# A change to a kernel

A Trainium2 kernel in raw Bass. Each change is traced through the code before it is run; then its result is given, and at the end why.

## The inputs

From the reference program:

~~~python
kernel_name = 'mk_perceiver_d1_seqx_r8_c2f74a'
~~~

The reference program's inputs, by name, type and shape:

~~~text
x: float32 [2, 32, 512]
ctx_4096: float32 [2, 512, 512]
fside_Bx32xSxS2_0: float32 [2, 32, 32, 512]
mask_BxSxS2_bk0: bool [2, 32, 512]
L0_xattn_Wq: float32 [512, 4096]
L0_xattn_Wk: float32 [512, 4096]
L0_xattn_Wv: float32 [512, 4096]
L0_xattn_Wo: float32 [4096, 512]
L0_attn_wq: float32 [512, 512]
L0_attn_bq: float32 [512]
L0_attn_wk: float32 [512, 512]
L0_attn_bk: float32 [512]
L0_attn_wv: float32 [512, 512]
L0_attn_bv: float32 [512]
L0_attn_wl: float32 [512, 512]
L0_attn_bl: float32 [512]
L0_ffn_w_gate: float32 [1376, 512]
L0_ffn_w_up: float32 [1376, 512]
L0_ffn_w_down: float32 [512, 1376]
~~~

## The kernel

This version passes the check below. Parts that the changes do not touch are left out, as marked.

~~~python
import concourse.bass as bass
from concourse import mybir
from contextlib import ExitStack
FP32 = mybir.dt.float32
BF16 = mybir.dt.bfloat16
INT32 = mybir.dt.int32
UINT8 = mybir.dt.uint8
ALU = mybir.AluOpType
ACT = mybir.ActivationFunctionType
AX = mybir.AxisListType
ABSMAX = bass.bass_isa.ReduceOp.absmax
MAX = bass.bass_isa.ReduceOp.max
P = 128
B, S, D = 2, 32, 512
KEYS = 512
ROWS = B * S
DH = 128
HG = 4
GROUPS = 32 // HG
DC = D // P
# ... lines 21 to 23 left out
INTER = 1376
HI = INTER // 2
IC = -(-HI // P)
ITAIL = HI - (IC - 1) * P
H_CUT = IC // 2 * P
HALF_D = D // 2
EPS = 1e-5
BIG = 1e30
RNE = 1.5 * 2.0 ** 23
QMAX = 127.0
RSQRT_SEED = float(0x5F3759DF - 2 ** 31)
def perceiver_layer(nc, x, wq, wk, wv, wo, ctx, fside, mask, awq, awk, awv, abq, abk, abv,
                    wgate, wup, wdown, wdown_tail, consts, out):
    stack = ExitStack()
    with stack:
        def sb(name, shape, dt=FP32):
            return stack.enter_context(nc.sbuf_tensor(name, shape, dt))
        def ps(name, shape, dt=FP32):
            return stack.enter_context(nc.psum_tensor(name, shape, dt))
        def sem(name):
            return stack.enter_context(nc.semaphore(name))
        def sems(name, n=2):
            return [sem(f"{name}{i}") for i in range(n)]
        W4 = HG * D
        wq_sb = [sb(f"wq_sb{s}", [P, W4]) for s in range(2)]
        wk_sb = [sb(f"wk_sb{s}", [P, W4]) for s in range(2)]
        wv_sb = [sb(f"wv_sb{s}", [P, W4]) for s in range(2)]
        wo_sb = [sb(f"wo_sb{s}", [P, W4]) for s in range(2)]
# ... lines 52 to 56 left out
        ident, fold, to_v, to_tok, swap = (const_sb[:, i, :] for i in range(5))
# ... lines 58 to 64 left out
        k_nat = sb("k_nat", [P, 2, D])
        k_T = sb("k_T", [P, B, DC, P])
        p_T = [sb(f"p_T{b}", [P, KC, P]) for b in range(B)]
        pv = sb("pv", [P, DC, HG, ROWS])
        pvf = pv[:, :, :, :].rearrange("p c h r -> p (c h r)")
        x_sb = pvf[:, 0:D]
        xn = pvf[:, D:2 * D]
# ... lines 72 to 77 left out
        bias_bc = [wo_sb[0][:, i * D:(i + 1) * D] for i in range(3)]
        stage = [sb(f"stage{s}", [P, 2 * IC * HALF_D]) for s in range(2)]
        mask_u8 = stage[1][:, 0:B * KEYS // 4].bitcast(UINT8).rearrange("p (b k) -> p b k", b=B)
        CW = -(-HI // 32) * 32
        chan_max = [sb(f"chan_max{s}", [P, CW]) for s in range(2)]
        chan_all = [sb(f"chan_all{s}", [P, CW]) for s in range(2)]
        chan_inv = sb("chan_inv", [P, CW // 32])
        gate_q = sb("gate_q", [P, DC, INTER], BF16)
        up_q = sb("up_q", [P, DC, INTER], BF16)
        down_q = sb("down_q", [P, 2, IC, D], BF16)
        gate_s = sb("gate_s", [P, HI])
        up_s = sb("up_s", [P, HI])
        down_s = sb("down_s", [P, HALF_D])
        q_scale = sb("q_scale", [P, 1])
        h_scale = sb("h_scale", [P, 1])
# ... lines 93 to 97 left out
        ps_s = ps("ps_s", [P, B, KEYS])
        ps_k = ps("ps_k", [P, 2, D])
        ps_v = ps("ps_v", [P, B, D])
        ps_qo = ps("ps_qo", [P, D])
        ps_out = ps("ps_out", [P, D])
        x_in, const_in, mask_in, ctx_in = (sem(n) for n in ("x_in", "const_in", "mask_in", "ctx_in"))
        ctx_low_in, side_low_in = sem("ctx_low_in"), sem("side_low_in")
# ... lines 105 to 111 stand in the diff
            sems(n) for n in ("k_nat_ready", "k_T_ready", "scores_ready", "p_T_ready", "pv_ready"))
        o_nat_ready, o_T_ready, out_added = sem("o_nat_ready"), sem("o_T_ready"), sem("out_added")
        q_nat_copied, q_T_copied = sem("q_nat_copied"), sem("q_T_copied")
        k_nat_copied, k_T_copied, p_T_copied, pv_copied = (
            sems(n) for n in ("k_nat_copied", "k_T_copied", "p_T_copied", "pv_copied"))
        o_nat_copied = sem("o_nat_copied")
        qo_emptied = sem("qo_emptied")
        maskadd_ready, side_ready = sem("maskadd_ready"), sem("side_ready")
        biased, max_ready, exp_done, inv_ready, scale_ready, probs_ready = (
            sems(n) for n in ("biased", "max_ready", "exp_done", "inv_ready", "scale_ready", "probs_ready"))
        live_ready, live_reduced, live_flag = sem("live_ready"), sem("live_reduced"), sem("live_flag")
        chan_max_ready, chan_all_ready, piece_done, tail_zeroed = (
# ... lines 124 to 130 stand in the diff
        ctx_flat = ctx_sb[:, :, :, :].rearrange("p b c d -> p (b c d)")
        ctxT_flat = ctxT_sb[:, :, :, :].rearrange("p b c d -> p (b c d)")
        w_half = k_nat[:, :, :].rearrange("p j d -> p (j d)")[:, 0:D]
        x1 = k_nat[:, :, :].rearrange("p j d -> p (j d)")[:, D:2 * D]
        xn2 = k_T[:, :, :, :].rearrange("p b c r -> p (b c r)")[:, 0:D]
        hT = k_T[:, :, :, :].rearrange("p b c r -> p (b c r)")[:, D:2 * D].rearrange("p (c m) -> p c m", c=DC)
        hT_v = p_T[0]
        xn2n = prob[1][:, 1, :]
        k_pad = ctx_flat[:, 0:1024].rearrange("p (h e) -> p h e", e=32)
        q_pad = ctx_flat[:, 1024:2048].rearrange("p (h e) -> p h e", e=32)
        k_flip = ctx_flat[:, 2048:3072].rearrange("p (h r) -> p h r", r=32)
        q_flip = ctx_flat[:, 3072:4096].rearrange("p (h r) -> p h r", r=32)
        k_diag = ctxT_flat[:, 0:2048].rearrange("p (i q t) -> p i q t", i=16, q=4)
# ... lines 144 to 148 left out
        e_sb = pvf[:, 512:1024].rearrange("p (n t) -> p n t", t=32)
        e_flip = prob[0][:, 0, :].rearrange("p (n h) -> p n h", h=32)
        ctx_nat = prob[0][:, 1, :].rearrange("p (d h) -> p d h", h=32)
        x2 = prob[1][:, 0, :]
        xn3 = prob[1][:, 1, :]
        head_max = sb("head_max", [P, 16])
        head_inv = sb("head_inv", [P, 16])
# ... lines 156 to 180 stand in the diff
            at = c % (H_CUT // P)
            return v[:, at, :] if c1 is None else v[:, at:at + c1 - c, :]
        def pv_of(b):
            dst = pv[:, :, :, b * S:(b + 1) * S].rearrange("p c h q -> p (c h) q")
            return dst, ps_v[:, b, :].rearrange("p (x q) -> p x q", q=S)
        block = stack.enter_context(nc.Block())
        def low_kept(eng):
            eng.wait_ge(live_flag, 1)
            return eng.value_load(live_int[0:1, 0:1], min_val=0, max_val=1)
        def either(eng, flag, part):
            with eng.If(flag):
                part(0)
            with eng.Else():
                part(LOW)
        def pieces_of(eng, i, part):
            for turn in range(3):
                with eng.If(i == turn):
                    part(2 * turn)
        @block.sync
        def _(sp):
            def group_of(w, g):
                return w[bass.ds(g, 1)].rearrange("o p n -> (o p) n")
            def load(dst, src, arrived):
                sp.dma_start(dst, src).then_inc(arrived, 16)
            def load_next_side(g, slot, k0):
                for b in range(B):
                    sp.wait_ge(p_T_ready[b], g)
                load_side(g + 1, slot, k0)
            def load_front(g, slot, between=lambda: None):
                sp.wait_ge(q_nat_ready, g + 1)
                load(wq_sb[slot][:, :], group_of(wq, g + 2), wq_in[slot])
                between()
                for j in range(2):
                    sp.wait_ge(k_nat_ready[j], g + 1)
                load(wk_sb[slot][:, :], group_of(wk, g + 2), wk_in[slot])
            def load_side(g, slot, k0, k1=KEYS, arrived=None):
                src = group_of(fside, g).rearrange("p (b k) -> p b k", b=B)
                load(prob[slot][:, :, k0:k1], src[:, :, k0:k1], arrived or fside_in[slot])
            def load_back(g, slot):
                sp.wait_ge(o_nat_ready, g)
                load(wv_sb[slot][:, :], group_of(wv, g + 1), wv_in[slot])
                sp.wait_ge(out_added, g)
                load(wo_sb[slot][:, :], group_of(wo, g + 1), wo_in[slot])
            def load_piece(n):
                s = n % 2
# ... lines 226 to 241 stand in the diff
                load(mask_u8[h * S:(h + 1) * S, :, :], mask, mask_in)
            load(wq_sb[0][:, :], group_of(wq, 0), wq_in[0])
            load(ctx_sb[:, :, KC - 1, :], ctx[:, :, KC - 1, :], ctx_in)
            load(wk_sb[0][:, :], group_of(wk, 0), wk_in[0])
            load_side(0, 0, LOW)
            load(wq_sb[1][:, :], group_of(wq, 1), wq_in[1])
            kept = low_kept(sp)
            def loads(k0):
                if k0 < LOW:
                    for b in range(B):
                        load(ctx_sb[:, b, 0:KC - 1, :], ctx[:, b, 0:KC - 1, :], ctx_low_in)
                    load_side(0, 0, 0, LOW, side_low_in)
                load(wk_sb[1][:, :], group_of(wk, 1), wk_in[1])
                load(wv_sb[0][:, :], group_of(wv, 0), wv_in[0])
                load(wo_sb[0][:, :], group_of(wo, 0), wo_in[0])
                load_front(0, 0)
                load_side(1, 1, k0)
                load(wv_sb[1][:, :], group_of(wv, 1), wv_in[1])
                load(wo_sb[1][:, :], group_of(wo, 1), wo_in[1])
                with sp.Fori(0, 2) as i:
                    load_next_side(2 * i + 1, 0, k0)
                    load_front(2 * i + 1, 1)
                    with sp.If(i == 0):
# ... lines 265 to 267 left out
                    def second_piece():
                        with sp.If(i == 0):
                            load_piece(1)
                    load_front(2 * i + 2, 0, second_piece)
                    with sp.If(i == 1):
# ... lines 273 to 280 left out
            either(sp, kept, loads)
            sp.wait_ge(q_nat_ready, GROUPS - 1)
            load(wq_sb[0][:, :], awk, wq_in[0])
            for j in range(2):
                sp.wait_ge(k_nat_ready[j], GROUPS - 1)
            load(wk_sb[0][:, :], awq, wk_in[0])
            load_piece(4)
            sp.wait_ge(o_nat_ready, GROUPS - 1)
            load(wv_sb[0][:, :], awv, wv_in[0])
            sp.wait_ge(out_added, GROUPS - 1)
            for i, a in enumerate((abk, abq, abv)):
                load(bias_bc[i], a.partition_broadcast(P), bias_in)
            load_piece(5)
            sp.wait_ge(T["y_done"], 1)
            for half in range(2):
                sp.dma_start(out[:, half * HALF_D:(half + 1) * HALF_D],
                             y_sb[half * ROWS:(half + 1) * ROWS, :]).then_inc(out_written, 16)
            sp.wait_ge(out_written, 32)
        @block.gpsimd
        def _(pool):
# ... lines 301 to 305 left out
            nc.gpsimd.tensor_scalar(maskadd[:, :, :], mask_u8[:, :, :], -1.0, BIG, ALU.add, ALU.mult).then_inc(maskadd_ready, 1)
            kept = low_kept(pool)
            pool.wait_ge(maskadd_ready, 1)
            def side(g, slot, turn, k0, first=False):
                pool.wait_ge(fside_in[slot], 16 * (turn + 1))
                if first and k0 < LOW:
                    pool.wait_ge(side_low_in, 16)
# ... lines 313 to 330 stand in the diff
                with pool.Fori(0, GROUPS // 2 - 1) as i:
                    with pool.If(i == 2):
                        divide(1)
                    side(2 * i + 2, 0, i + 1, k0)
                    with pool.If(i == 1):
                        channel_max(1)
                    with pool.If(i == 2):
                        channel_max(2)
                    side(2 * i + 3, 1, i + 1, k0)
                    with pool.If(i == 0):
# ... lines 341 to 347 stand in the diff
            nc.gpsimd.memset(ctx_flat[:, 0:2048], 0.0).then_inc(T["pads_zeroed"], 1)
            nc.gpsimd.memset(ctxT_flat[:, 0:3712], 0.0).then_inc(T["pads_zeroed"], 1)
            pool.wait_ge(T["pads_zeroed"], 2)
# ... lines 351 to 362 stand in the diff
        def _(act):
            act.dma_start(const_sb[:, :, :], consts).then_inc(const_in, 16)
            for h in range(2, HG):
                act.dma_start(mask_u8[h * S:(h + 1) * S, :, :], mask).then_inc(mask_in, 16)
            def copy(dst, src):
                return nc.scalar.activation(dst, src, ACT.Copy)
            act.wait_ge(const_in, 16)
            copy(ident_bf[:, :], ident).then_inc(ident_bf_ready, 1)
            act.wait_ge(xT_ready, 1)
            copy(xT[:, :, :], ps_qo[:, 0:DC * ROWS].rearrange("p (c r) -> p c r", c=DC)).then_inc(qo_emptied, 1)
            def copy_context_T(n):
                c = KC - 1 - n
                for b in range(B):
                    act.wait_ge(ctxT_ready[b], n + 1)
                    copy(ctxT_sb[:, b, :, c * P:(c + 1) * P], ps_s[:, b, :].rearrange("p (m k) -> p m k", m=DC))\
                        .then_inc(ctxT_copied[b], 1)
            def exponentials(g, slot, k0):
                for b in range(B):
                    act.wait_ge(max_ready[b], g + 1)
                    p = prob[slot][:, b, k0:KEYS]
                    nc.scalar.activation(p, p, ACT.Exp, bias=row_negmax[:, b:b + 1],
                                         accum_out=row_sum[:, b:b + 1]).then_inc(exp_done[b], 1)
            def copy_q(g):
                act.wait_ge(q_nat_ready, g + 1)
                nc.scalar.activation(q_nat[:, :], ps_qo[:, 0:2 * DH], ACT.Copy, scale=q_scale[:, :]).then_inc(q_nat_copied, 1)
            def copy_q_T(g):
                act.wait_ge(q_T_ready, g + 1)
                copy(q_T[:, :, :].rearrange("p j r -> p (j r)"), ps_qo[:, 0:2 * P]).then_inc(q_T_copied, 1)
            def copy_k(g):
                for j in range(2):
                    act.wait_ge(k_nat_ready[j], g + 1)
                    copy(k_nat[:, j, :], ps_k[:, j, :]).then_inc(k_nat_copied[j], 1)
            def copy_k_T(g):
                for j in range(2):
                    act.wait_ge(k_T_ready[j], g + 1)
                    copy(*k_T_halves(j)).then_inc(k_T_copied[j], 1)
            def step(g, slot, k0, front=True, following=True):
                c0 = k0 // P
                for b in range(B):
                    act.wait_ge(p_T_ready[b], g)
                    copy(p_T[b][:, c0:KC, :].rearrange("p c m -> p (c m)"), ps_s[:, b, k0:KEYS]).then_inc(p_T_copied[b], 1)
                if front:
                    copy_q_T(g)
                for b in range(B):
                    act.wait_ge(pv_ready[b], g)
                    copy(*pv_of(b)).then_inc(pv_copied[b], 1)
# ... lines 409 to 411 left out
                act.wait_ge(o_nat_ready, g)
                copy(o_nat[:, :], ps_qo[:, 0:2 * DH]).then_inc(o_nat_copied, 1)
                act.wait_ge(o_T_ready, g)
                copy(o_T[:, :, :].rearrange("p j r -> p (j r)"), ps_qo[:, 0:2 * P]).then_inc(qo_emptied, 1)
# ... lines 416 to 426 left out
            def main(k0):
                for n in range(1, KC - k0 // P):
                    copy_context_T(n)
                exponentials(0, 0, k0)
                copy_q(1)
                with act.Fori(0, GROUPS // 2 - 1) as i:
                    step(2 * i + 1, 1, k0)
                    step(2 * i + 2, 0, k0)
# ... lines 435 to 451 stand in the diff
            nc.scalar.activation(e_sb, e_sb, ACT.Exp, scale=HD ** -0.5).then_inc(T["head_exp"], 1)
            act.wait_ge(T["v_flipped"], 1)
# ... lines 454 to 459 stand in the diff
                .then_inc(T["xqT_copied"], 1)
            act.wait_ge(T["tok_perm"], 1)
            copy(x2_tok[:, :], ps_out[:, 0:HALF_D]).then_inc(T["x2_tok_copied"], 1)
            for n in range(2):
                at = slice(n * HI // 2, (n + 1) * HI // 2)
                act.wait_ge(T["gate_scaled"], n + 1)
                nc.scalar.activation(sig[:, at], g_act[:, at], ACT.Silu).then_inc(T["sig_ready"], 1)
            act.wait_ge(T["hqT_ready"], 1)
            copy(h_T[:, 0:H_CUT // P, :], hq_ps(0, H_CUT // P)).then_inc(T["hqT_copied"], 1)
        @block.vector
        def _(dve):
            v = nc.vector
            count = [0]
            def link(ins):
                count[0] += 1
                ins.then_inc(dve_step, 1)
                dve.wait_ge(dve_step, count[0])
            def centre(dst, src):
                link(v.bn_stats(ln_stats[:, :], src))
                link(v.bn_aggr(ln_mv[:, :], ln_stats[:, :]))
                return v.tensor_scalar(dst, src, ln_mv[:, 0:1], None, ALU.subtract)
            def inverse_deviation(y):
                a, u, y0 = (ln_y[:, i:i + 1] for i in range(3))
                v1, v2 = ln_v[:, 0:1], ln_v[:, 1:2]
                link(v.tensor_scalar(v1, ln_mv[:, 1:2], EPS, (16.0 / 3.0) ** 2, ALU.add, ALU.mult))
                v.tensor_scalar(v2, ln_mv[:, 1:2], EPS, 4.0, ALU.add, ALU.mult)
                link(v.tensor_scalar(ln_i[:, :], v1.bitcast(INT32), 1, None, ALU.logical_shift_right))
                link(v.tensor_scalar(y0.bitcast(INT32), ln_i[:, :], -1.0, RSQRT_SEED, ALU.mult, ALU.add))
                link(v.scalar_tensor_tensor(out=a, in0=y0, scalar=v1, in1=y0, op0=ALU.mult, op1=ALU.mult))
                link(v.scalar_tensor_tensor(out=u, in0=a, scalar=10.0 / 3.0, in1=a, op0=ALU.subtract, op1=ALU.mult))
# ... lines 490 to 503 stand in the diff
                blocks = CW if n < 4 else HALF_D
                allmax = chan_all[s][:, 0:width]
# ... lines 506 to 513 stand in the diff
                inv = chan_inv[:, 0:blocks // 32, None]
                v.reciprocal(inv, flip.rearrange("p (j k) -> p j k", k=32)[:, :, 0:1]).then_inc(scale_step, 1)
                dve.wait_ge(scale_step, 3 * n + 3)
# ... lines 517 to 537 stand in the diff
                    p = prob[slot][:, b, k0:KEYS]
                    dve.wait_ge(scores_ready[b], g + 1)
                    v.scalar_tensor_tensor(out=p, in0=ps_s[:, b, k0:KEYS], scalar=DH ** -0.5, in1=p,
                                           op0=ALU.mult, op1=ALU.add).then_inc(biased[b], 1)
                    dve.wait_ge(biased[b], g + 1)
                    v.tensor_reduce(row_negmax[:, b:b + 1], p, AX.X, ALU.max, negate=True).then_inc(max_ready[b], 1)
                for b in range(B):
# ... lines 545 to 548 left out
                    v.scalar_tensor_tensor(out=row_scale[:, b:b + 1], in0=row_negmax[:, b:b + 1], scalar=0.1 * BIG,
                                           in1=row_inv[:, b:b + 1], op0=ALU.is_lt, op1=ALU.mult)\
                        .then_inc(scale_ready[b], 1)
                    dve.wait_ge(scale_ready[b], g + 1)
                    v.tensor_scalar(p, p, row_scale[:, b:b + 1], None, ALU.mult).then_inc(probs_ready[b], 1)
            dve.wait_ge(mask_in, 16 * HG)
            v.tensor_reduce(live[:, :], mask_u8[:, :, 0:LOW], AX.XY, ALU.max).then_inc(live_ready, 1)
            dve.wait_ge(x_in, 16 * 2)
            centre(xn, x_sb).then_inc(xn_ready, 1)
            inverse_deviation(q_scale[:, :]).then_inc(q_scale_ready, 1)
            for s in range(2):
                link(v.memset(chan_all[s][:, HI:CW], 1.0))
            kept = low_kept(dve)
            def finish(n):
                piece_scale(n)
                if n % 2 == 0:
                    piece_divide(n)
                    piece_round(n)
            def main(k0):
                softmax(0, 0, k0)
                with dve.Fori(0, GROUPS // 2 - 1) as i:
                    softmax(2 * i + 1, 1, k0)
                    with dve.If(i == 1):
                        finish(0)
                        piece_max(1)
                    with dve.If(i == 2):
                        piece_round(1)
                        piece_max(2)
                    softmax(2 * i + 2, 0, k0)
                    with dve.If(i == 0):
                        piece_max(0)
                    with dve.If(i == 1):
                        piece_scale(1)
                    with dve.If(i == 2):
                        finish(2)
                softmax(GROUPS - 1, 1, k0)
            either(dve, kept, main)
            piece_max(3)
# ... lines 587 to 598 stand in the diff
                                              op0=ALU.mult, op1=ALU.add)
# ... lines 600 to 622 stand in the diff
            dve.wait_ge(T["head_exp"], 1)
            v.transpose(e_flip.rearrange("p n h -> p (n h)"), e_sb.rearrange("p n t -> p (n t)")).then_inc(T["e_flipped"], 1)
            dve.wait_ge(T["v_flipped"], 1)
            for c in (0, 1):
                v.tensor_copy(v_diag[32 * c:32 * c + 32, :, c, 0:HD],
                              v_flip[32 * c:32 * c + 32, :, 0:16].rearrange("p d n -> p n d")).then_inc(T["v_diag_ready"], 1)
            piece_scale(5)
            dve.wait_ge(T["ctx_ready"], 1)
            cx = ps_qo[:, 0:16 * VW].rearrange("p (n e) -> p n e", e=VW)
            link(v.reciprocal(head_inv[:, :, None], cx[:, :, HD:VW]))
            link(v.tensor_tensor(out=ctx_pad[:, :, 0:16].rearrange("p d n -> p n d"), in0=cx[:, :, 0:HD],
                                 in1=head_inv[:, :, None].broadcast_to([P, 16, HD]), op=ALU.mult))
            link(v.transpose(ctx_nat.rearrange("p d h -> p (d h)"), ctx_pad.rearrange("p d r -> p (d r)")))
            dve.wait_ge(T["x1_copied"], 1)
            link(v.tensor_tensor(out=x2.rearrange("p (h d) -> p h d", d=HD), in0=x1.rearrange("p (h d) -> p h d", d=HD),
                                 in1=ctx_nat.rearrange("p d h -> p h d"), op=ALU.add))
            amax, sx, inv, f_scale, q_step = (tok[:, i:i + 1] for i in (0, 1, 2, 8, 9))
            link(centre(xn3, x2))
            v.tensor_reduce(amax, xn3, AX.X, ALU.max, apply_absolute_value=True)
            link(inverse_deviation(f_scale))
            link(v.tensor_scalar(sx, amax, f_scale, 1.0 / QMAX, ALU.mult, ALU.mult))
            link(v.tensor_scalar(sx, sx, 1e-8, None, ALU.max))
            link(v.reciprocal(inv, sx))
            v.tensor_copy(tok[:, 3:4], sx).then_inc(T["sx_ready"], 1)
# ... lines 647 to 657 stand in the diff
                at = slice(n * HQ, (n + 1) * HQ)
                v.scalar_tensor_tensor(out=g_act[:, at], in0=ps_k[:, n, 0:HQ], scalar=tok[:, 4:5], in1=gate_s[:, at],
                                       op0=ALU.mult, op1=ALU.mult).then_inc(T["gate_scaled"], 1)
            for n in range(2):
                at = slice(n * HQ, (n + 1) * HQ)
                dve.wait_ge(T["sig_ready"], n + 1)
                link(v.tensor_tensor(out=u_act[:, at], in0=sig[:, at], in1=up_s[:, at], op=ALU.mult))
                dve.wait_ge(T["up_ready"], n + 1)
                link(v.scalar_tensor_tensor(out=h_act[:, at], in0=ps_v[:, n, 0:HQ], scalar=tok[:, 4:5], in1=u_act[:, at],
                                            op0=ALU.mult, op1=ALU.mult))
            hm, hs, hinv = tok[:, 5:6], tok[:, 6:7], tok[:, 7:8]
            v.tensor_reduce(hm, h_act, AX.X, ALU.max, apply_absolute_value=True).then_inc(T["h_max_ready"], 1)
            dve.wait_ge(T["h_swapped"], 1)
            link(v.tensor_tensor(out=hs, in0=ps_s[:, 0, 0:1], in1=hm, op=ALU.max))
            link(v.tensor_scalar(hs, hs, 1.0 / QMAX, 1e-8, ALU.mult, ALU.max))
            link(v.reciprocal(hinv, hs))
            parts = (slice(0, H_CUT), slice(H_CUT, HI))
            for at in parts:
                v.tensor_scalar(h_act[:, at], h_act[:, at], hinv, RNE, ALU.mult, ALU.add).then_inc(T["h_stepped"], 1)
            for n, at in enumerate(parts):
                dve.wait_ge(T["h_stepped"], n + 1)
                v.tensor_scalar(h_bf[:, at], h_act[:, at], RNE, None, ALU.subtract).then_inc(T["h_q_ready"], 1)
            dve.wait_ge(T["hqT_ready"], 2)
            v.tensor_copy(h_T[:, H_CUT // P:IC - 1, :], hq_ps(H_CUT // P, IC - 1)).then_inc(T["hqT_copied"], 1)
            v.tensor_copy(h_T[0:ITAIL, IC - 1, :], hq_ps(IC - 1)[0:ITAIL, :]).then_inc(T["hqT_copied"], 1)
            dve.wait_ge(T["y_ready"], 1)
            link(v.scalar_tensor_tensor(out=y_sb, in0=ps_out[:, 0:HALF_D], scalar=hs, in1=down_s[:, :],
                                        op0=ALU.mult, op1=ALU.mult))
            v.tensor_tensor(out=y_sb, in0=y_sb, in1=x2_tok[:, :], op=ALU.add).then_inc(T["y_done"], 1)
        @block.tensor
        def _(pe):
            mm = nc.tensor.matmul
            tr = nc.tensor.transpose
            def lo(half):
                return slice(half * ROWS, (half + 1) * ROWS)
            pe.wait_ge(const_in, 16)
            pe.wait_ge(x_in, 16 * 2)
            mm(ps_out[:, :], ident[0:ROWS, :], x_sb[0:ROWS, :], start=True, stop=True)
            pe.wait_ge(xn_ready, 1)
            for c in range(DC):
                last = tr(ps_qo[:, c * ROWS:(c + 1) * ROWS], xn[0:ROWS, c * P:(c + 1) * P], ident[0:ROWS, 0:ROWS])
            last.then_inc(xT_ready, 1)
            def queries(g, slot, turn):
                pe.wait_ge(wq_in[slot], 16 * (turn + 1))
# ... lines 702 to 711 left out
            def keys_side(g, slot, turn):
                pe.wait_ge(wk_in[slot], 16 * (turn + 1))
# ... lines 714 to 719 left out
            def keys_side_T(g):
                for j in range(2):
                    pe.wait_ge(k_nat_copied[j], g + 1)
                for m in range(DC):
                    for j in range(2):
                        at = (m % 2) * 2 * P + j * P
# ... lines 726 to 751 left out
            def values(g, slot, turn, j):
# ... lines 753 to 762 left out
                if j:
                    last.then_inc(o_nat_ready, 1)
# ... lines 765 to 769 left out
            def output(g, slot, turn, j):
# ... lines 771 to 777 left out
                if j:
                    last.then_inc(out_added, 1)
            def step(g, turn, slot, back_turn, k0, front=True, following=None):
# ... lines 781 to 797 left out
                if following is not None:
                    queries(g + 1, 1 - slot, following)
                output(*back, 1)
            def context_T(n):
                c = KC - 1 - n
                for b in range(B):
                    if n:
                        pe.wait_ge(ctxT_copied[b], n)
                    for m in range(DC):
                        last = tr(ps_s[:, b, m * P:(m + 1) * P], ctx_sb[:, b, c, m * P:(m + 1) * P], ident)
# ... lines 808 to 816 left out
            def main(k0):
# ... lines 818 to 826 left out
                with pe.Fori(0, GROUPS // 2 - 1) as i:
                    step(2 * i + 1, i, 1, i, k0, following=i + 1)
                    step(2 * i + 2, i + 1, 0, i, k0, following=i + 1)
                step(GROUPS - 1, GROUPS // 2 - 1, 1, GROUPS // 2 - 1, k0)
                step(GROUPS, None, 0, GROUPS // 2 - 1, k0, front=False)
            either(pe, kept, main)
            pe.wait_ge(T["half_copied"], 1)
# ... lines 834 to 853 stand in the diff
            pe.wait_ge(T["q_flipped"], 1)
            pe.wait_ge(T["k_diag_ready"], 4)
            for i in range(16):
                c = i % 4
                last = mm(ps_s[32 * c:32 * c + 32, 1, (i // 4) * P:(i // 4 + 1) * P], q_flip[:, :, i],
                          k_diag[:, i, :, :].rearrange("p q t -> p (q t)"), start=True, stop=True)
            last.then_inc(T["head_scores"], 1)
            project(wv_sb, hT_v, ps_v[:, 0, :], range(2, DC)).then_inc(T["v_ready"], 1)
            pe.wait_ge(T["e_flipped"], 1)
# ... lines 863 to 867 left out
            last.then_inc(T["ctx_ready"], 1)
            pe.wait_ge(T["sx_ready"], 1)
            for half in range(2):
                mm(ps_out[lo(half), 0:HALF_D], to_tok[:, lo(half)], x2[:, half * HALF_D:(half + 1) * HALF_D], start=True, stop=True)
            mm(ps_out[:, HALF_D:HALF_D + 1], to_tok, tok[:, 3:4], start=True, stop=True).then_inc(T["tok_perm"], 1)
            pe.wait_ge(T["xq_ready"], 1)
            pe.wait_ge(ident_bf_ready, 1)
            xq_ps = ps_s[:, 1, 0:256].bitcast(BF16)
            for c in range(DC):
                last = tr(xq_ps[:, c * P:(c + 1) * P], xq_bf[:, c * P:(c + 1) * P], ident_bf[:, :])
            last.then_inc(T["xqT_ready"], 1)
            pe.wait_ge(T["xqT_copied"], 1)
            HQ = HI // 2
            pe.wait_ge(piece_done, 4)
            for n in range(2):
                for w, dst, done in ((gate_q, ps_k, "gate_ready"), (up_q, ps_v, "up_ready")):
                    for c in range(DC):
                        for half in range(2):
                            at = half * HI + n * HQ
                            last = mm(dst[lo(half), n, 0:HQ], xq_T[:, c, :], w[:, c, at:at + HQ], start=c == 0, stop=c == DC - 1)
                    last.then_inc(T[done], 1)
            pe.wait_ge(T["h_max_ready"], 1)
            mm(ps_s[:, 0, 0:1], swap, tok[:, 5:6], start=True, stop=True).then_inc(T["h_swapped"], 1)
            for c in range(IC):
                n = P if c < IC - 1 else ITAIL
# ... lines 893 to 898 left out
            pe.wait_ge(piece_done, 6)
# ... lines 900 to 958 left out
~~~

## The check

Each version is built for the chip and then run in the instruction-level simulator with its race detector on. The run must end, and the outputs must be finite and agree with the reference within bounds. A version can fail by a data race, a semaphore race, a deadlock, NaN or inf, wrong values, a read of memory that it has not written, or a refusal by the build. The simulator fills memory that was never written with NaN and refuses most reads of bytes that still belong to an earlier tile. The race detector takes semaphore waits and drains, with what follows from them, as order. Queue order serves between TensorE's matmuls and transposes, except in the row-tile case below; on another engine it does not order a compute instruction's write after an earlier compute instruction's read, whatever the distance. It also counts as data races, when nothing orders them, two engines on one PSUM bank and 32-partition quadrant, reads included; two matmuls from different row tiles of one tiling mode into one bank and quadrant; and two Pool instructions in which different Q7 cores both read or both write the same 16 partitions, the cores being counted from each operand's start partition. A wait on an engine's compute instruction covers its earlier compute instructions. Most reads of SBUF or PSUM bytes last written under another tensor's name are refused, padding included.

## Change 1, to the kernel above

~~~diff
--- before.py
+++ after.py
@@ -105,7 +105,7 @@
         ctxT_ready, ctxT_copied = sems("ctxT_ready"), sems("ctxT_copied")
         wq_in, wk_in, wv_in, wo_in, fside_in = (sems(n) for n in ("wq_in", "wk_in", "wv_in", "wo_in", "fside_in"))
         bias_in = sem("bias_in")
-        stage_in = sems("stage_in")
+        stage_in, last_piece_in = sems("stage_in"), sems("last_piece_in")
         out_written = sem("out_written")
         xT_ready, q_nat_ready, q_T_ready = sem("xT_ready"), sem("q_nat_ready"), sem("q_T_ready")
         k_nat_ready, k_T_ready, scores_ready, p_T_ready, pv_ready = (
@@ -124,7 +124,8 @@
             sem(n) for n in ("chan_max_ready", "chan_all_ready", "piece_done", "tail_zeroed"))
         inv_filled, scaled_on_pool, scaled_on_dve, scale_step = (
             sem(n) for n in ("inv_filled", "scaled_on_pool", "scaled_on_dve", "scale_step"))
-        dve_step = sem("dve_step")
+        dve_step, act_step = sem("dve_step"), sem("act_step")
+        scales_copied = sem("scales_copied")
         xn_ready, q_scale_ready = sem("xn_ready"), sem("q_scale_ready")
         ident_bf_ready = sem("ident_bf_ready")
         t = {}
@@ -156,25 +157,46 @@
         tok = sb("tok", [P, 12])
         g_act, u_act = wq_sb[1][:, 0:HI], wq_sb[1][:, HI:2 * HI]
         sig, h_act = wk_sb[1][:, 0:HI], wk_sb[1][:, HI:2 * HI]
-        x2_tok, y_sb = wv_sb[1][:, 0:HALF_D], wv_sb[1][:, HALF_D:D]
-        xq_bf = wv_sb[1][:, D:D + D // 2].bitcast(BF16)
-        xq_T = wv_sb[1][:, 2 * D:2 * D + DC * ROWS // 2].bitcast(BF16).rearrange("p (c m) -> p c m", c=DC)
-        h_bf = wo_sb[1][:, 0:HI // 2].bitcast(BF16)
-        h_T = wo_sb[1][:, HI:HI + IC * P // 2].bitcast(BF16).rearrange("p (c m) -> p c m", c=IC)
+        xq_bf = wq_sb[1][:, 2 * HI:2 * HI + D // 2].bitcast(BF16)
+        at = 2 * HI + D // 2
+        xq_T = wq_sb[1][:, at:at + DC * ROWS // 2].bitcast(BF16).rearrange("p (c m) -> p c m", c=DC)
+        h_bf = wk_sb[1][:, 2 * HI:2 * HI + HI // 2].bitcast(BF16)
+        x2_tok, y_sb = wo_sb[0][:, 3 * D:3 * D + HALF_D], wo_sb[0][:, 3 * D + HALF_D:4 * D]
+        h_T = ctx_flat[:, 2048:2048 + IC * P // 2].bitcast(BF16).rearrange("p (c m) -> p c m", c=IC)
         T = {}
         for n in ("half_copied x1_ready x1_copied xn2_ready hT_ready hT_copied hTv_ready hTv_copied k_ready q_ready "
                   "v_ready pads_zeroed k_flipped k_diag_ready q_flipped v_flipped v_diag_ready head_scores "
-                  "xn2n_ready h_stepped shifted head_exp e_flipped ctx_ready x2_ready sx_ready tok_perm xq_ready xqT_ready xqT_copied gate_ready "
+                  "h_scale_ready xn2n_ready h_stepped shifted head_exp e_flipped ctx_ready x2_ready sx_ready tok_perm xq_ready xqT_ready xqT_copied gate_ready "
                   "up_ready gate_scaled sig_ready h_max_ready h_swapped h_q_ready hqT_ready hqT_copied "
                   "y_ready y_done x2_tok_copied").split():
             T[n] = sem("t_" + n)
         def k_T_halves(bank):
             dst = k_T[:, :, 2 * bank:2 * bank + 2, :].rearrange("p b c (h q) -> p b (c h) q", q=S)
             return dst, ps_k[:, bank, :].rearrange("p (x b q) -> p b x q", b=B, q=S)
-        def piece_views(n):
-            width, chunks = (HI, DC) if n < 4 else (HALF_D, 2 * IC)
-            w = stage[n % 2][:, 0:chunks * width].rearrange("p (c o) -> p c o", c=chunks)
-            return w, chan_max[n % 2][:, 0:width][:, None, :].broadcast_to([P, chunks, width])
+        def piece_parts(n):
+            if n < 4:
+                return [stage[n % 2][:, 0:DC * HI].rearrange("p (c o) -> p c o", c=DC)]
+            if n == 4:
+                return [stage[0][:, :].rearrange("p (c o) -> p c o", c=2 * IC)]
+            return [buf[1][:, 0:IC * HALF_D].rearrange("p (c o) -> p c o", c=IC) for buf in (wv_sb, wo_sb)]
+        def piece_scaling(eng, n, done):
+            for w in piece_parts(n):
+                inv = chan_max[n % 2][:, 0:w.shape[2]][:, None, :].broadcast_to([P, w.shape[1], w.shape[2]])
+                eng.tensor_tensor(out=w, in0=w, in1=inv, op=ALU.mult).then_inc(done, 1)
+        def scale_rows(n):
+            rows, width = slice(ROWS * (n % 2), ROWS * (n % 2) + ROWS), HI if n < 4 else HALF_D
+            return (gate_s, up_s, down_s)[n // 2][rows, :], chan_all[n % 2][rows, 0:width]
+        def piece_integers(n):
+            h = n % 2
+            if n < 4:
+                return [(gate_q, up_q)[n // 2][:, :, h * HI:(h + 1) * HI]]
+            dst = down_q[:, :, :, h * HALF_D:(h + 1) * HALF_D]
+            return [dst.rearrange("p h c o -> p (h c) o")] if n == 4 else [dst[:, i] for i in range(2)]
+        def tail_rows(n):
+            parts = piece_parts(n)
+            if n == 4:
+                return [parts[0][:, IC - 1, :], parts[0][:, 2 * IC - 1, :]]
+            return [w[:, IC - 1, :] for w in parts]
         def hq_ps(c, c1=None):
             bank = ps_qo[:, :] if c < H_CUT // P else ps_s[:, 1, :]
             v = bank[:, 0:H_CUT // 2].bitcast(BF16).rearrange("p (c m) -> p c m", m=P)
@@ -226,16 +248,17 @@
                 if n == 1:
                     sp.wait_ge(maskadd_ready, 1)
                     sp.wait_ge(live_ready, 1)
-                if n >= 2:
+                if 2 <= n < 5:
                     sp.wait_ge(piece_done, n - 1)
                 if n < 4:
                     load(stage[s][:, 0:DC * HI], (wgate, wup)[n // 2][n % 2], stage_in[s])
-                else:
-                    dst = stage[s][:, :].rearrange("p (h c n) -> p h c n", h=2, c=IC)
-                    sp.wait_ge(tail_zeroed, n - 3)
-                    for h in range(2):
-                        load(dst[:, h, 0:IC - 1, :], wdown[n % 2, :, h], stage_in[s])
-                    load(dst[0:ITAIL, :, IC - 1, :], wdown_tail[n % 2], stage_in[s])
+                    return
+                sp.wait_ge(tail_zeroed, 2 * (n - 3))
+                for h in range(2):
+                    w = piece_parts(4)[0][:, h * IC:(h + 1) * IC, :] if n == 4 else piece_parts(5)[h]
+                    arrived = stage_in[0] if n == 4 else last_piece_in[h]
+                    load(w[:, 0:IC - 1, :], wdown[n % 2, :, h], arrived)
+                    load(w[0:ITAIL, IC - 1, :], wdown_tail[n % 2][:, h], arrived)
             for half in range(2):
                 load(x_sb[half * ROWS:(half + 1) * ROWS, :], x, x_in)
             for h in range(2):
@@ -313,18 +336,20 @@
                 p = prob[slot][:, :, k0:KEYS]
                 nc.gpsimd.tensor_tensor(out=p, in0=p, in1=maskadd[:, :, k0:KEYS], op=ALU.add).then_inc(side_ready, 1)
             def zero_tail(n):
-                pool.wait_ge(piece_done, n - 1)
-                z = stage[n % 2][:, :].rearrange("p (h c n) -> p h c n", h=2, c=IC)
-                nc.gpsimd.memset(z[:, :, IC - 1, :], 0.0).then_inc(tail_zeroed, 1)
+                if n == 4:
+                    pool.wait_ge(piece_done, 3)
+                for i, rows in enumerate(tail_rows(n)):
+                    if n == 5:
+                        pool.wait_ge((o_nat_ready, out_added)[i], GROUPS)
+                    nc.gpsimd.memset(rows, 0.0).then_inc(tail_zeroed, 1)
             def channel_max(n):
                 w = HI if n < 4 else HALF_D
-                pool.wait_ge(chan_max_ready, n + 1 if n < 5 else 7)
+                pool.wait_ge(chan_max_ready, n + 1)
                 nc.gpsimd.partition_all_reduce(chan_all[n % 2][:, 0:w], chan_max[n % 2][:, 0:w], P, ABSMAX)\
                     .then_inc(chan_all_ready, 1)
             def divide(n):
                 pool.wait_ge(inv_filled, n + 1)
-                w, inv = piece_views(n)
-                nc.gpsimd.tensor_tensor(out=w, in0=w, in1=inv, op=ALU.mult).then_inc(scaled_on_pool, 1)
+                piece_scaling(nc.gpsimd, n, scaled_on_pool)
             def main(k0):
                 side(0, 0, 0, k0, first=True)
                 side(1, 1, 0, k0)
@@ -341,7 +366,7 @@
                         channel_max(0)
             either(pool, kept, main)
             zero_tail(4)
-            pool.wait_ge(tail_zeroed, 1)
+            pool.wait_ge(tail_zeroed, 2)
             channel_max(3)
             pool.wait_ge(pv_ready[1], GROUPS)
             pool.wait_ge(chan_all_ready, 4)
@@ -351,12 +376,11 @@
             for c in range(4):
                 nc.gpsimd.memset(v_diag[32 * c:32 * c + 32, :, c, HD:VW], 1.0).then_inc(T["pads_zeroed"], 1)
             pool.wait_ge(T["pads_zeroed"], 6)
+            zero_tail(5)
             divide(3)
             channel_max(4)
-            zero_tail(5)
-            pool.wait_ge(inv_filled, 5)
-            w, inv = piece_views(4)
-            nc.gpsimd.tensor_tensor(out=w, in0=w, in1=inv, op=ALU.mult).then_inc(scaled_on_dve, 1)
+            divide(4)
+            pool.wait_ge(scales_copied, 1)
             channel_max(5)
             divide(5)
         @block.scalar
@@ -435,17 +459,31 @@
                 step(GROUPS - 1, 1, k0, following=False)
                 step(GROUPS, None, k0, front=False, following=False)
             either(act, kept, main)
+            def copy_scales(n):
+                act.wait_ge(scale_step, 3 * n + 1)
+                copy(*scale_rows(n)).then_inc(scales_copied, 1)
+            def round_piece(n):
+                act.wait_ge(scaled_on_pool, (2, 3, 5)[n - 3])
+                for w, dst in zip(piece_parts(n), piece_integers(n)):
+                    act_steps[0] += 1
+                    nc.scalar.activation(w, w, ACT.Copy, bias=RNE).then_inc(act_step, 1)
+                    act.wait_ge(act_step, act_steps[0])
+                    last = nc.scalar.activation(dst, w, ACT.Copy, bias=-RNE)
+                last.then_inc(piece_done, 1)
+            act_steps = [0]
             act.wait_ge(out_added, GROUPS)
             copy(w_half, ps_out[:, :]).then_inc(T["half_copied"], 1)
             act.wait_ge(T["hT_ready"], 1)
-            copy(hT[:, 2:DC, :], ps_v[:, 1, 0:2 * P].rearrange("p (c m) -> p c m", c=2)).then_inc(T["hT_copied"], 1)
+            copy(hT[:, :, :], ps_v[:, 0, :].rearrange("p (c m) -> p c m", c=DC)).then_inc(T["hT_copied"], 1)
+            act.wait_ge(T["h_scale_ready"], 1)
+            nc.scalar.activation(xn2n, xn2, ACT.Copy, scale=h_scale[:, :]).then_inc(T["xn2n_ready"], 1)
             act.wait_ge(T["x1_ready"], 1)
             act.wait_ge(T["xn2_ready"], 1)
             copy(x1, ps_s[:, 0, :]).then_inc(T["x1_copied"], 1)
             act.wait_ge(T["hTv_ready"], 1)
             copy(hT_v[:, :, :], ps_out[:, :].rearrange("p (c m) -> p c m", c=DC)).then_inc(T["hTv_copied"], 1)
             act.wait_ge(T["k_flipped"], 1)
-            for q in (2, 3):
+            for q in range(4):
                 copy(k_diag[32 * q:32 * q + 32, :, q, :],
                      k_flip[32 * q:32 * q + 32, :, 0:16].rearrange("p t i -> p i t")).then_inc(T["k_diag_ready"], 1)
             act.wait_ge(T["shifted"], 1)
@@ -454,6 +492,9 @@
             for c in (2, 3):
                 copy(v_diag[32 * c:32 * c + 32, :, c, 0:HD],
                      v_flip[32 * c:32 * c + 32, :, 0:16].rearrange("p d n -> p n d")).then_inc(T["v_diag_ready"], 1)
+            for n in (3, 4, 5):
+                copy_scales(n)
+                round_piece(n)
             act.wait_ge(T["xqT_ready"], 1)
             copy(xq_T[:, :, :].rearrange("p c (q i) -> p c q i", i=16),
                  ps_s[:, 1, 0:256].bitcast(BF16).rearrange("p (c q r) -> p c q r", c=DC, q=4)[:, :, :, 0:16])\
@@ -490,14 +531,20 @@
                 link(v.scalar_tensor_tensor(out=y0, in0=u, scalar=5.0, in1=y0, op0=ALU.add, op1=ALU.mult))
                 link(v.scalar_tensor_tensor(out=a, in0=y0, scalar=v2, in1=y0, op0=ALU.mult, op1=ALU.mult))
                 return v.scalar_tensor_tensor(out=y, in0=a, scalar=3.0, in1=y0, op0=ALU.subtract, op1=ALU.mult)
-            def piece_max(n, part=None):
+            def piece_max(n):
                 s = n % 2
-                dve.wait_ge(stage_in[s], 16 * (n // 2 + 1) if n < 4 else 16 * 5)
-                w, _ = piece_views(n)
-                width = w.shape[2]
-                at = slice(0, width) if part is None else slice(part * width // 2, (part + 1) * width // 2)
-                v.tensor_reduce(chan_max[s][:, at], w[:, :, at].rearrange("p c o -> p o c"), AX.X, ALU.max,
+                dve.wait_ge(stage_in[s], 16 * (n // 2 + 1) if n < 4 else 16 * 6)
+                w = piece_parts(n)[0]
+                v.tensor_reduce(chan_max[s][:, 0:w.shape[2]], w.rearrange("p c o -> p o c"), AX.X, ALU.max,
                                 apply_absolute_value=True).then_inc(chan_max_ready, 1)
+            def last_piece_max(part):
+                dve.wait_ge(last_piece_in[part], 32)
+                got = chan_max[1][:, part * HALF_D:(part + 1) * HALF_D]
+                link(v.tensor_reduce(got, piece_parts(5)[part].rearrange("p c o -> p o c"), AX.X, ALU.max,
+                                     apply_absolute_value=True))
+                if part:
+                    v.tensor_tensor(out=chan_max[1][:, 0:HALF_D], in0=chan_max[1][:, 0:HALF_D], in1=got, op=ALU.max)\
+                        .then_inc(chan_max_ready, 1)
             def piece_scale(n):
                 s, h = n % 2, n % 2
                 width = HI if n < 4 else HALF_D
@@ -506,8 +553,8 @@
                 dve.wait_ge(chan_all_ready, n + 1)
                 v.tensor_scalar(allmax, allmax, 1.0 / QMAX, 1e-8, ALU.mult, ALU.max).then_inc(scale_step, 1)
                 dve.wait_ge(scale_step, 3 * n + 1)
-                scale = (gate_s, gate_s, up_s, up_s, down_s, down_s)[n]
-                v.tensor_copy(scale[ROWS * h:ROWS * h + ROWS, :], allmax[ROWS * h:ROWS * h + ROWS, :])
+                if n < 3:
+                    v.tensor_copy(*scale_rows(n))
                 flip = chan_max[s][:, 0:blocks]
                 v.transpose(flip, chan_all[s][:, 0:blocks]).then_inc(scale_step, 1)
                 dve.wait_ge(scale_step, 3 * n + 2)
@@ -517,21 +564,12 @@
                 v.transpose(flip.rearrange("p (j k) -> p j k", k=32), inv.broadcast_to([P, blocks // 32, 32]))\
                     .then_inc(inv_filled, 1)
             def piece_divide(n):
-                w, inv = piece_views(n)
                 dve.wait_ge(inv_filled, n + 1)
-                v.tensor_tensor(out=w, in0=w, in1=inv, op=ALU.mult).then_inc(scaled_on_dve, 1)
+                piece_scaling(v, n, scaled_on_dve)
             def piece_round(n):
-                w, _ = piece_views(n)
-                h = n % 2
-                if h:
-                    dve.wait_ge(scaled_on_pool, n // 2 + 1)
-                else:
-                    dve.wait_ge(scaled_on_dve, n // 2 + 1)
-                if n < 4:
-                    dst = (gate_q, up_q)[n // 2][:, :, h * HI:(h + 1) * HI]
-                else:
-                    dst = down_q[:, :, :, h * HALF_D:(h + 1) * HALF_D].rearrange("p h c o -> p (h c) o")
-                v.tensor_scalar(dst, w, RNE, RNE, ALU.add, ALU.subtract).then_inc(piece_done, 1)
+                dve.wait_ge(scaled_on_pool if n % 2 else scaled_on_dve, n // 2 + 1)
+                v.tensor_scalar(piece_integers(n)[0], piece_parts(n)[0], RNE, RNE, ALU.add, ALU.subtract)\
+                    .then_inc(piece_done, 1)
             def softmax(g, slot, k0):
                 dve.wait_ge(side_ready, g + 1)
                 for b in range(B):
@@ -587,12 +625,8 @@
             piece_scale(3)
             dve.wait_ge(T["x1_ready"], 1)
             centre(xn2, ps_s[:, 0, :]).then_inc(T["xn2_ready"], 1)
-            link(inverse_deviation(h_scale[:, :]))
-            dve.wait_ge(T["hT_ready"], 1)
-            v.tensor_copy(hT[:, 0:2, :], ps_v[:, 0, 0:2 * P].rearrange("p (c m) -> p c m", c=2)).then_inc(T["hT_copied"], 1)
-            v.tensor_scalar(xn2n, xn2, h_scale[:, :], None, ALU.mult).then_inc(T["xn2n_ready"], 1)
+            inverse_deviation(h_scale[:, :]).then_inc(T["h_scale_ready"], 1)
             piece_max(4)
-            piece_round(3)
             def biased_heads(dst, src, bias):
                 return v.scalar_tensor_tensor(out=dst[:, :, 0:HD], in0=src.rearrange("p (h d) -> p h d", d=HD),
                                               scalar=h_scale[:, :], in1=bias.rearrange("p (h d) -> p h d", d=HD),
@@ -600,23 +634,20 @@
             dve.wait_ge(bias_in, 48)
             dve.wait_ge(T["pads_zeroed"], 6)
             dve.wait_ge(T["k_ready"], 1)
+            dve.wait_ge(T["h_scale_ready"], 1)
             link(biased_heads(k_pad, ps_k[:, 0, :], bias_bc[0]))
             v.transpose(k_flip.rearrange("p h r -> p (h r)"), k_pad.rearrange("p h e -> p (h e)")).then_inc(T["k_flipped"], 1)
-            dve.wait_ge(T["k_flipped"], 1)
-            for q in (0, 1):
-                v.tensor_copy(k_diag[32 * q:32 * q + 32, :, q, :],
-                              k_flip[32 * q:32 * q + 32, :, 0:16].rearrange("p t i -> p i t")).then_inc(T["k_diag_ready"], 1)
-            piece_scale(4)
+            last_piece_max(0)
             dve.wait_ge(T["q_ready"], 1)
             link(biased_heads(q_pad, ps_k[:, 1, :], bias_bc[1]))
             v.transpose(q_flip.rearrange("p h r -> p (h r)"), q_pad.rearrange("p h e -> p (h e)")).then_inc(T["q_flipped"], 1)
-            piece_max(5, part=0)
+            piece_scale(4)
             dve.wait_ge(T["head_scores"], 1)
             sc = ps_s[:, 1, :].rearrange("p (n t) -> p n t", t=32)
             link(v.tensor_reduce(head_max[:, :], sc, AX.X, ALU.max))
             v.tensor_tensor(out=e_sb, in0=sc, in1=head_max[:, :, None].broadcast_to([P, 16, 32]),
                             op=ALU.subtract).then_inc(T["shifted"], 1)
-            piece_max(5, part=1)
+            last_piece_max(1)
             dve.wait_ge(T["v_ready"], 1)
             link(v.tensor_tensor(out=v_nat, in0=ps_v[:, 0, :], in1=bias_bc[2], op=ALU.add))
             v.transpose(v_flip, v_nat.rearrange("p (t d) -> p d t", d=HD)).then_inc(T["v_flipped"], 1)
@@ -647,11 +678,9 @@
             link(v.tensor_tensor(out=q_step, in0=f_scale, in1=inv, op=ALU.mult))
             link(v.tensor_scalar(xn3, xn3, q_step, RNE, ALU.mult, ALU.add))
             v.tensor_scalar(xq_bf, xn3, RNE, None, ALU.subtract).then_inc(T["xq_ready"], 1)
-            piece_round(4)
             dve.wait_ge(T["tok_perm"], 1)
             dve.wait_ge(T["x2_tok_copied"], 1)
             link(v.tensor_copy(tok[:, 4:5], ps_out[:, HALF_D:HALF_D + 1]))
-            piece_round(5)
             HQ = HI // 2
             for n in range(2):
                 dve.wait_ge(T["gate_ready"], n + 1)
@@ -834,20 +863,21 @@
             mm(ps_s[:, 0, :], fold, w_half, start=True, stop=True).then_inc(T["x1_ready"], 1)
             pe.wait_ge(T["xn2_ready"], 1)
             for c in range(DC):
-                last = tr(ps_v[:, c // 2, c % 2 * P:(c % 2 + 1) * P], xn2[:, c * P:(c + 1) * P], ident)
+                last = tr(ps_v[:, 0, c * P:(c + 1) * P], xn2[:, c * P:(c + 1) * P], ident)
             last.then_inc(T["hT_ready"], 1)
             def project(buf, src, dst, chunks):
                 for c in chunks:
                     last = mm(dst, src[:, c, :], buf[0][:, c * D:(c + 1) * D], start=c == 0, stop=c == DC - 1)
                 return last
-            for have, got, buf, dst, done in ((2, wq_in, wq_sb, ps_k[:, 0, :], "k_ready"), (2, wk_in, wk_sb, ps_k[:, 1, :], "q_ready")):
-                pe.wait_ge(got[0], 16 * (GROUPS // 2 + 1))
-                pe.wait_ge(T["hT_copied"], have)
-                project(buf, hT, dst, range(DC)).then_inc(T[done], 1)
+            pe.wait_ge(wq_in[0], 16 * (GROUPS // 2 + 1))
+            pe.wait_ge(T["hT_copied"], 1)
+            project(wq_sb, hT, ps_k[:, 0, :], range(DC)).then_inc(T["k_ready"], 1)
             pe.wait_ge(T["xn2n_ready"], 1)
             for c in range(DC):
                 last = tr(ps_out[:, c * P:(c + 1) * P], xn2n[:, c * P:(c + 1) * P], to_v)
             last.then_inc(T["hTv_ready"], 1)
+            pe.wait_ge(wk_in[0], 16 * (GROUPS // 2 + 1))
+            project(wk_sb, hT, ps_k[:, 1, :], range(DC)).then_inc(T["q_ready"], 1)
             pe.wait_ge(wv_in[0], 16 * (GROUPS // 2 + 1))
             pe.wait_ge(T["hTv_copied"], 1)
             project(wv_sb, hT_v, ps_v[:, 0, :], range(2))
~~~

### Trace

1. The hunks, in order.
   - Semaphores: `last_piece_in` (two), `act_step`, `scales_copied` and, in the `T` list, `h_scale_ready` are added.
   - Views: `xq_bf` and `xq_T` move to `wq_sb[1]`, `h_bf` to `wk_sb[1]`, `x2_tok` and `y_sb` to `wo_sb[0]`, `h_T` to `ctx_flat`. `piece_parts` puts piece 5 in `wv_sb[1]` and `wo_sb[1]`.
   - SP `load_piece`: no `piece_done` wait for n=5, `tail_zeroed` thresholds 2 and 4, piece 5 arrives on `last_piece_in`.
   - Pool: `zero_tail` is split. `zero_tail(5)` now stands before `divide(3)`. `divide(4)` counts on `scaled_on_pool`, and `scales_copied` is awaited before `channel_max(5)`.
   - ACT: takes scale copies and rounding of pieces 3 to 5, all of `hT`, `xn2n`, and all of `k_diag`.
   - DVE: `last_piece_max` is new, some rounding and copies go, and `piece_scale(4)` comes later.
   - PE: `hT` transposes all go to `ps_v` bank 0, and the q projection moves after the `xn2n` transposes.

2. Sizes. HI = 688, IC = 6, ITAIL = 48, HALF_D = 256, CW = 704. `xq_bf` is columns 1376:1632 and `xq_T` 1632:1760 of 2048. `h_bf` is 1376:1720. Each part of piece 5 is 6*256 = 1536 columns. `h_T` is 2048:2432 of `ctx_flat`. `x2_tok` and `y_sb` are 1536:2048 of `wo_sb[0]`, beside the biases in 0:1536. The second half of `last_piece_max` is `chan_max[1]` 256:512, inside 704. All fit.

3. Could `load_piece(5)` overwrite live weights? `zero_tail(5)` waits `o_nat_ready` 8 before its memset in `wv_sb[1]` and `out_added` 8 before that in `wo_sb[1]`. SP then waits `tail_zeroed` 2*(5-3) = 4. The last use of both buffers is group 7. This closes. For piece 4, Pool waits `piece_done` 3 and SP waits `tail_zeroed` 2 and `piece_done` 3, so piece 2 has left `stage[0]`.

4. Counts. Piece 4 makes 4 loads on `stage_in[0]` after pieces 0 and 2: 16*6 = 96, as `piece_max` waits. Each `last_piece_in[h]` gets two loads, 32. `scaled_on_pool` goes 1 (piece 1), 2 (piece 3), 3 (piece 4), 5 (two parts of piece 5), which matches `(2, 3, 5)[n - 3]`. `piece_done` goes 1 to 3 on DVE, then 4 to 6 on ACT. ACT's fourth follows `scale_step` 10, issued by DVE after its third rounding, so the increments are ordered.

5. Who still reads `chan_max[1]` when piece 5 starts? `piece_scaling` for n=3 uses `inv = chan_max[n % 2][:, 0:w.shape[2]]`, hence Pool's `divide(3)` reads `chan_max[1][:, 0:688]`. DVE's `last_piece_max(0)` writes `got = chan_max[1][:, 0:256]`. The question is what puts that write after that read.

6. Pool's order at the end is `pads_zeroed` 6, `zero_tail(5)`, `divide(3)`, `channel_max(4)`, `divide(4)`, wait `scales_copied`, `channel_max(5)`, `divide(5)`. The completion of `divide(3)` is announced by `scaled_on_pool` 2, or is covered by a wait on a later Pool increment: `chan_all_ready` 5 and above, or `scaled_on_pool` 3.

7. DVE's waits before `last_piece_max(0)`, after `piece_scale(3)`:
   - `x1_ready` 1, from PE after `half_copied`.
   - `stage_in[0]` 96 in `piece_max(4)`. Those loads follow `tail_zeroed` 2, from `zero_tail(4)`.
   - `bias_in` 48, after `out_added` 7.
   - `pads_zeroed` 6, before `divide(3)` in Pool's program.
   - `k_ready`, whose chain is `wq_in[0]`, `hT_copied`, `hT_ready`, `xn2_ready`. No Pool division is in it.
   - `h_scale_ready`, DVE's own.
   - `last_piece_in[0]` 32, after SP's wait on `tail_zeroed` 4. Pool's fourth tail memset stands directly before `divide(3)`.
   None covers `scaled_on_pool` 2.

8. Could the removed lines have carried the order? Previously `zero_tail(5)` waited `piece_done` 4, SP's `load_piece(5)` did too, and `piece_round(3)` on DVE itself waited `scaled_on_pool` 2. All three are gone: rounding 3 is ACT's, SP's wait is `if 2 <= n < 5`, and Pool waits PE counters only. `piece_scale(4)`, which would wait `chan_all_ready` 5 behind `divide(3)`, now stands after `last_piece_max(0)` and the q transpose. ACT's `round_piece(3)` does wait `scaled_on_pool` 2, but nothing ACT sends DVE after it is awaited before this point.

9. In time the two also can overlap. Both Pool's `divide(3)` and SP's loads become free just after the tail memsets. The division covers 4*688 = 2752 elements per partition; at about 2.6 cycles per element, as the Trainium skill's GPSIMD Engine Reference gives for two-input work, that is near 6 us. The load to `wv_sb[1]` may land within that time. Engines are ordered only through semaphores, and none is present. The write-after-read pair on `chan_max[1][:, 0:256]` is unordered whatever the timing.

10. The other overwrites. `channel_max(5)` writes `chan_all[1]`, which ACT's `copy_scales(3)` reads; Pool waits `scales_copied` 1, which closes it. DVE's transpose read of `chan_all[1]` precedes `inv_filled` 4, awaited in `divide(3)`. The second write, `last_piece_max(1)`, comes after `piece_scale(4)` and its `chan_all_ready` 5, so only part 0 is exposed.

11. Deadlock? ACT reaches `copy_scales(3)` after `head_exp` and `v_flipped`. Pool's `channel_max(5)` needs `scales_copied` 1 and `chan_max_ready` 6, and DVE issues both `last_piece_max(1)` and `v_flipped` before its `piece_scale(5)` waits `chan_all_ready` 6. ACT's rounding of piece 5 then follows `divide(5)`. No cycle appears.

12. `h_T` over `k_flip`: ACT's `k_diag` reads lead through PE's `k_diag_ready` 4 and `head_scores` to the late writes. `x2_tok` over the last part of `wo_sb[0]`: PE's group 6 use lies before `out_added` 8. In PSUM, ACT reads all of `ps_v` bank 0 for `hT`, and PE's next write there waits `hTv_copied`, later in ACT's program. `copy(x1, ps_s[:, 0, :])` waits `xn2_ready`, so DVE has left that bank. These close.

13. Forecast: the one fault found is the unordered pair of Pool's read of `chan_max[1]` in `divide(3)` and DVE's write in `last_piece_max(0)`. It is present on every schedule as a missing edge, and no hang or refusal was found ahead of it. The race detector is expected to report a data race.

Verdict before the run: it fails with a data race (chance of passing: 4 in 100).

### Result

The version failed with a data race.

~~~text
RaceCondition: Single-core race (core 0)
WRITE(chan_max1) without proper synchronization with prior op READ(chan_max1) which is Pool instruction #45, but this WRITE is only synchronized with Pool instructions through #43.
Prior Instruction I-461 :  PL TensorTensor wait:S[inv_filled]>=4 out=[dt.float32@stage1_set:[[3072, 128], [1, 2752]]] in=[dt.float32@stage1_set:[[3072, 128], [1, 2752]], dt.float32@chan_max1_set:[[704, 128], [0, 4], [1, 688]]] op=AluOpType.mult  update:S[scaled_on_pool]++1
Current Instruction I-1216 : DVE TensorReduce wait:S[last_piece_in0]>=32 out=[dt.float32@chan_max1_set:[[704, 128], [1, 256]]] in=[dt.float32@wv_sb1_set:[[2048, 128], [1, 256], [256, 6]]] op=AluOpType.max axis=AxisListType.X apply_absolute_value=True  update:S[dve_step]++1
Prior Instruction Traceback:
  File 
~~~

## Trying a fix

Steps 5 to 8 found it: I-461, the read of `chan_max1` under `inv_filled` 4, is Pool's `divide(3)`; I-1216, under `last_piece_in0` 32, is `last_piece_max(0)` writing columns 0:256. DVE must await `scaled_on_pool` 2 first.

~~~diff
--- before.py
+++ after.py
@@ -638,4 +638,5 @@
             link(biased_heads(k_pad, ps_k[:, 0, :], bias_bc[0]))
             v.transpose(k_flip.rearrange("p h r -> p (h r)"), k_pad.rearrange("p h e -> p (h e)")).then_inc(T["k_flipped"], 1)
+            dve.wait_ge(scaled_on_pool, 2)
             last_piece_max(0)
             dve.wait_ge(T["q_ready"], 1)
~~~

`scaled_on_pool` reaches 2 only when `divide(3)` completes, so the write now follows the read. `divide(3)` needs `inv_filled` 4 and PE counters of group 7, all given before this wait, so no cycle arises. The third increment needs `inv_filled` 5, which DVE gives later in `piece_scale(4)`, so the wait stays unambiguous. The second part is covered by `chan_all_ready` 5. What remains is a race the first one hid, perhaps in a left-out view. Chance of passing: 88 in 100.

The patched version passed the check.

The run confirms that the added wait closes the race and that no deadlock or further race shows in the simulator; the patched version was not run on a chip. The patch cures the fault with the one order needed. It gives up the overlap of DVE's first-half maximum, and of the DVE work behind it, with `divide(3)`. Moving `last_piece_max(0)` itself after `piece_scale(4)`, whose wait for `chan_all_ready` 5 already lies behind that division, would also give the order (not run).

## Why change 1 failed

The deciding rule, from the Trainium skill's architecture page, is that engines run in parallel and synchronise only through semaphores. Before the change, `piece_round(3)` stood on DVE ahead of `piece_max(5, part=0)`, and its wait for `scaled_on_pool` 2 put the write after Pool's read. A chip could be harmed: the reciprocals for piece 3 could be overwritten with channel maxima while Pool still multiplies by them (not run).

The trace in hindsight. The forecast was right, and by the real cause. Steps 5, 7 and 8 decided the case: the shared columns, DVE's waits and the lost ones. The message settles that the waits on `last_piece_in` carry no order as far as the division. The pass of the patched version supports the closures in steps 3, 4, 10, 11 and 12, as it differs from the failing version only by the added wait. Step 3's group 7 and step 12's group 6 uses rest partly on left-out bodies of `values` and `output`. The timing in step 9 is an estimate, not run.

To carry over. When work moves from one engine to another, list the waits that leave with it and check each later access on the old engine that may have relied on them for its order after another engine's read or write. Here, loads gated by a Pool memset placed before the Pool read could not order that read.
